# A change to a kernel

A Trainium2 kernel in raw Bass for eight cores. Each change is traced through the code before it is run; then its result is given, and at the end why.

## The inputs

From the reference program:

~~~python
kernel_name = 'mk_adaln_d1_jaxref_r8_c58ec4'
~~~

The reference program's inputs, by name, type and shape, before any split over the cores:

~~~text
L0_attn_x: float32 [8, 512, 128]
L0_attn_wq: float32 [1024, 128]
L0_attn_wk: float32 [1024, 128]
L0_attn_wv: float32 [1024, 128]
L0_attn_wo: float32 [128, 1024]
L0_ffn_g_shared: float32 [128]
L0_ffn_W1_s: float32 [2, 128, 512]
L0_ffn_b1_s: float32 [2, 512]
L0_ffn_W2_s: float32 [2, 512, 128]
L0_ffn_b2_s: float32 [2, 128]
L0_ffn_g_routed: float32 [128]
L0_ffn_W1_r: float32 [8, 128, 512]
L0_ffn_b1_r: float32 [8, 512]
L0_ffn_W2_r: float32 [8, 512, 128]
L0_ffn_b2_r: float32 [8, 128]
L0_ffn_centroids: float32 [128, 8]
L0_c: float32 [8, 128]
L0_wmod: float32 [128, 768]
~~~

## The kernel

This version passes the check below. Parts that the changes do not touch are left out, as marked.

~~~python
from contextlib import ExitStack
import concourse.bass as bass
from concourse import mybir
F32 = mybir.dt.float32
F32R = mybir.dt.float32r
ACT = mybir.ActivationFunctionType
ALU = mybir.AluOpType
AX = mybir.AxisListType
CORES = 8
P = 128
SEQ, C = 512, 128
CHUNKS, DH = 16, 64
PAIRS = CHUNKS // 2
GT = SEQ // CHUNKS
NPOS = GT * CHUNKS
GROUPS = SEQ // GT
QUADS, GQ = SEQ // P, P // GT
IT = NPOS // P
KQ = GQ * IT
TILES = QUADS * KQ
E_S, E_R, HID = 2, 8, 512
E = E_S + E_R
HT = HID // P
TOPK = 2
EPS_LN = 1e-5
EPS_RMS = float(2.0 ** -23)
EULER = 2.718281828459045
RING_S, RING_T, RING_P = 3, 2, 6
RING_H, RING_G, RING_Y, RING_W = 2, 4, 5, 2
EARLY = 7
T_LAG = 5
QK_AT, V_AT, Y_AT = (0, 3, 8, 11), (6, 14), (13, 15, 15, 15)
QK_OUT, QK_LO, V_OUT = 0, 1, 0
PV_AT = (13, 13, 13, 13, 17, 17, 17, 17)
O_AT = 18
TAIL, LAST_TAIL = 32, 77
LAST_PV, LAST_O, LAST_Y = (70, 73), 73, 75
LAST = 97
HALF_SEQ = SEQ // 2
E_HALVED = 6
HALF_TWO = (0, HALF_SEQ)
UNITS = ([(e, h, t, HALF_SEQ) for t in HALF_TWO for e in range(E_HALVED) for h in range(HT)]
         + [(e, h, 0, SEQ) for e in range(E_HALVED, E - 1) for h in range(HT)]
         + [(E - 1, h, t, HALF_SEQ) for t in HALF_TWO for h in range(HT)])
NU, NA = len(UNITS), E_HALVED * HT
MOD_AT, MOD_STEP, WARM, KEEP_WARM = 3, 2, 8, 5
SPLIT_PLAN = ((9, 33), (34, 38), (39, 43), (44, 45), (46, 48), (49, 51), (52, 53), (54, 56), (68, 73), (82, 83), (84, 88))
SPLIT_SLOTS = [k for first, last in SPLIT_PLAN for k in range(first, last)]
COPY_BEHIND = (1, 2, 5)
FIRST_V_AT = (1, 2)
A_AT = (66, 67, 69, 70, 70, 74, 74, 77, 78, 78, 78, 79, 79, 80, 81, 81, 82, 82, 82, 82, 85, 85, 87, 89, 90, 90, 91, 91, 94, 94,
        94, 95, 96)
ROUTE_STEP = 13
W2_LAG, END = 4, 9
GATES_AT = 31
SUMS = 1 + E_R
SUM_AT = (34, 48, 51, 52, 53, 56, 63, 65, 69, 74)
BACK_AT = 70
def end_of(n):
    e = min(n + 1, E - 1)
    return max(u for u in range(NU) if UNITS[u][0] == e and (n != SUMS - 1 or UNITS[u][2] == 0))
def sum_of(e):
    return max(0, e - E_S + 1)
def chain(eng, sem):
    seen = [0]
    def link(ins):
        seen[0] += 1
        ins.then_inc(sem, 1)
        eng.wait_ge(sem, seen[0])
    return link
def program(nc, dram):
    with ExitStack() as ctx:
        sem = lambda name: ctx.enter_context(nc.semaphore(name))
        sb = lambda name, shape, dt=F32: ctx.enter_context(nc.sbuf_tensor("t_" + name, shape, dt))
        psum = lambda name: ctx.enter_context(nc.psum_tensor(name, [P, 512], F32))
        ident, lower = sb("ident", [P, P]), sb("lower", [P, E_R, E_R])
        x, hT, hTq = sb("x", [P, QUADS, C]), sb("hT", [P, QUADS, P]), sb("hTq", [P, QUADS, P])
        mod = sb("mod", [P, 4, C])
        modT = sb("modT", [P, 3])
        unH, unL = sb("unH", [P, SEQ], F32R), sb("unL", [P, SEQ], F32R)
        wq, wk, wv, wo = (sb(name, [P, CHUNKS * DH]) for name in ("wq", "wk", "wv", "wo"))
        raw = sb("raw", [P, RING_W, 2, HID])
        b1, b2T, cent, g2 = sb("b1", [P, E * HT]), sb("b2T", [P, E]), sb("cent", [P, E_R]), sb("g2", [P, 2])
        b2s = sb("b2s", [P, 1])
        centH, centL = sb("centH", [P, E_R], F32R), sb("centL", [P, E_R], F32R)
        w_early = {name: sb("e" + name, [P, EARLY, HID], F32R) for name in ("w1H", "w1L", "w2H", "w2L")}
        cT, ec, sc = sb("cT", [P, 1]), sb("ec", [P, 1]), sb("sc", [P, 1])
        wmod = raw[:].rearrange("p r k n -> p (r k n)")[:, 0:6 * C]
        stats, mv, rstd = sb("stats", [P, 6]), sb("mv", [P, QUADS, 2]), sb("rstd", [P, QUADS])
        sign, signT = sb("sign", [P, 2, C]), sb("signT", [P, 1])
        Q, KH, KL = (sb(name, [P, 2, GQ, NPOS], F32R) for name in ("Q", "KH", "KL"))
        V = sb("V", [P, 2, GQ, IT, DH])
        prob = sb("prob", [P, RING_P, NPOS])
        PT = sb("PT", [P, GQ, IT, NPOS])
        O = sb("O", [P, PAIRS, P])
        nmax, den, rden = (sb(name, [P, RING_P]) for name in ("nmax", "den", "rden"))
        xq, uq, unq, gu = (sb(name, [P, C]) for name in ("xq", "uq", "unq", "gu"))
        sq, scB = unq, gu
        mv2, rstd2, ms, rr, inv = sb("mv2", [P, 2]), sb("rstd2", [P, 1]), sb("ms", [P, 1]), sb("rr", [P, 1]), sb("inv", [P, 1])
        euler, minus_half = sb("euler", [P, E_R]), sb("minus_half", [P, 1])
        neg_logit, score = sb("neg_logit", [P, QUADS, E_R]), sb("score", [P, QUADS, E_R])
        total, rank, gate = sb("total", [P, 1]), sb("rank", [P, E_R]), sb("gate", [P, QUADS, E_R])
        higher, same = sb("higher", [P, E_R, E_R]), sb("same", [P, E_R, E_R])
        gT = sb("gT", [P, SEQ])
        gates = nc.dram_tensor("gates", (E_R, SEQ), F32, kind="Internal").ap()
        GH, GL = KH[:, 1], KL[:, 1]
        acc = PT[:, 3, 3, :]
        def part(n):
            return PT[:, n // IT, n % IT, :]
        w_late = (Q[:, 0], KH[:, 0], KL[:, 0])
        W_PARTS = ("w1H", "w1L", "w2H", "w2L")
        def weights(name, e):
            return w_early[name][:, e, :] if e < EARLY else w_late[e - EARLY][:, W_PARTS.index(name), :]
        bank_s = [psum("bank_s%d" % i) for i in range(RING_S)]
        bank_t = [psum("bank_t%d" % i) for i in range(RING_T)]
        bank_o, bank_qkv, bank_yu = psum("bank_o"), psum("bank_qkv"), psum("bank_yu")
        VW = IT * DH
        ps_y, ps_u = bank_yu[:, 0:C], bank_yu[:, C:2 * C]
        first_k, first_q = (bank_s[0], bank_s[1], bank_s[2], bank_qkv), (bank_yu, bank_o)
        first_v = (bank_t[1][:, 0:VW], bank_t[1][:, VW:2 * VW], bank_o[:, 0:VW], bank_o[:, VW:2 * VW])
        ps_mod, ps_modT, ps_z = bank_yu, bank_t[1][:, 0:2], bank_t[0]
        bank_h, bank_y = (bank_s[0], bank_s[1]), (bank_t[0], bank_t[1], bank_o, bank_s[2], bank_qkv)
        bank_x, bank_back = bank_yu, (bank_yu, bank_t[0])
        c_loaded, small_loaded = sem("c_loaded"), sem("small_loaded")
        wmod_loaded = [sem("wmod_loaded%d" % i) for i in range(2)]
        x_loaded = [sem("x_loaded%d" % q) for q in range(QUADS)]
        wk_loaded = [sem("wk_loaded%d" % i) for i in range(2)]
        wq_loaded, hq_ready, wv_loaded, wo_loaded = sem("wq_loaded"), sem("hq_ready"), sem("wv_loaded"), sem("wo_loaded")
        expert_loaded = [sem("expert_loaded%d" % i) for i in range(RING_W)]
        const_ready, exp_c, silu_ready, modT_done, modT_ready, mod_done, mod_out, wo_ready = map(sem, (
            "const_ready", "exp_c", "silu_ready", "modT_done", "modT_ready", "mod_done", "mod_out", "wo_ready"))
        mv_ready, rstd_ready, z_ready, zT_done, h_ready = map(sem, (
            "mv_ready", "rstd_ready", "z_ready", "zT_done", "h_ready"))
        first_k_done, qk_done, part_hi, part_lo, k_copied, v_done, v_ready = map(sem, (
            "first_k_done", "qk_done", "part_hi", "part_lo", "k_copied", "v_done", "v_ready"))
        s_done, max_done, exp_done, rden_done, p_scaled, t_done, t_out, pv_done, o_dve, o_act, y_done = map(sem, (
            "s_done", "max_done", "exp_done", "rden_done", "p_scaled", "t_done", "t_out", "pv_done", "o_dve", "o_act",
            "y_done"))
        x_new, mv2_ready, rstd2_ready, u_ready, ms_ready, rr_ready, un_ready, x_out = map(sem, (
            "x_new", "mv2_ready", "rstd2_ready", "u_ready", "ms_ready", "rr_ready", "un_ready", "x_out"))
        unT_done, un_hi, un_lo, logit_done, logit_out, score_exp, cent_ready = map(sem, (
            "unT_done", "un_hi", "un_lo", "logit_done", "logit_out", "score_exp", "cent_ready"))
        w_split, h_done, g_ready, g_hi, g_lo, w2_done, y_gated, acc_done = map(sem, (
            "w_split", "h_done", "g_ready", "g_hi", "g_lo", "w2_done", "y_gated", "acc_done"))
        gate_ready, gT_done, gT_out, gate_out, back_done, res_ready, stored = map(sem, (
            "gate_ready", "gT_done", "gT_out", "gate_out", "back_done", "res_ready", "stored"))
        gates_stored, gate_loaded = sem("gates_stored"), [sem("gate_loaded%d" % i) for i in range(2)]
        dve_chain, pool_chain = sem("dve_chain"), sem("pool_chain")
        HALF = (slice(0, DH), slice(DH, P))
        def wait(eng, s, count):
            if count > 0:
                eng.wait_ge(s, count)
        def by_group(rows, bank):
            return bank[rows, :].rearrange("p (c g t) -> p c g t", c=4, g=GQ)
        def into_groups(buf, rows, par, half, odd):
            v = buf[rows, par, :, :].rearrange("p g (c o t) -> p o c g t", o=2, t=GT)
            return v[:, odd, 4 * half:4 * half + 4]
        def o_half(m, p, odd):
            slot = (2 * p + m) % GQ
            return (O[HALF[odd], :, slot * GT:(slot + 1) * GT],
                    bank_o[HALF[m], :].rearrange("p (c o t) -> p o c t", o=2, t=GT)[:, odd])
        def qk_bank(quad, f):
            return first_q[f - 2] if quad == 0 else bank_qkv
        def v_bank(quad, slot):
            return first_v[slot] if quad == 0 else bank_qkv[:, slot % 2 * VW:(slot % 2 + 1) * VW]
        def tail_quad(k, offset):
            if k == LAST_TAIL + offset:
                return QUADS - 1
            q, r = divmod(k - TAIL - offset, KQ)
            return q if r == 0 and 0 <= q < QUADS - 1 else None
        def out_pair(k):
            if k == LAST_O:
                return GROUPS // 2 - 1
            p, r = divmod(k - O_AT, 8)
            return p if r == 0 and 0 <= p < GROUPS // 2 - 1 else None
        def units_at(k):
            return [u for u, at in enumerate(A_AT) if at == k]
        def y_bank(s, t0):
            return bank_y[(s + (s == SUMS - 1 and t0 > 0)) % RING_Y]
        def g_buffer(u):
            return prob[:, (TILES + u % RING_G) % RING_P, 0:UNITS[u][3]]
        LATE_UNITS = range(len(A_AT), NU + END)
        def pe_qk(pe, quad, f):
            w, half = (wk, wq)[f // 2], f % 2
            if quad == 0:
                pe.wait_ge(wq_loaded, 16)
            else:
                if quad > 1 or f > 1:
                    pe.wait_ge(v_ready, GQ * quad + f - f % 2)
                if f % 2:
                    pe.wait_ge(part_lo, 2 * (4 * quad + f))
            pe.wait_ge(*((h_ready, quad + 1) if f < 2 else (hq_ready, quad + 1)))
            for c in range(4):
                pair = 4 * half + c
                mm = pe.matmul(qk_bank(quad, f)[:, c * P:(c + 1) * P], w[:, pair * P:(pair + 1) * P], (hT, hTq)[f // 2][:, quad, :],
                               start=True, stop=True)
            mm.then_inc(qk_done, 1)
        def pe_first_k(pe, n):
            half, odd = divmod(n, 2)
            if odd == 0:
                pe.wait_ge(wk_loaded[half], 16)
            pe.wait_ge(h_ready, 1)
            for c in range(4):
                chunk = 2 * (4 * half + c) + odd
                for m in range(2):
                    mm = pe.matmul(first_k[n][HALF[m], c * P:(c + 1) * P], wk[:, chunk * DH:(chunk + 1) * DH],
                                   hT[:, 0, :], start=True, stop=True, tile_position=(0, m * DH))
            mm.then_inc(first_k_done, 1)
        def pe_v(pe, quad, slot):
            if quad == 0 and slot == 0:
                pe.wait_ge(wv_loaded, 16)
            if quad == 0 and slot == 2:
                pe.wait_ge(part_lo, 8)
            if quad and slot % 2 == 0:
                pe.wait_ge(part_lo, 2 * (4 * quad + slot) + 4)
            rows = wv[:].rearrange("p (a c d) -> p c a d", c=4, d=DH)
            for c in range(4):
                mm = pe.matmul(v_bank(quad, slot)[c * GT:(c + 1) * GT, :], hT[:, quad, slot * GT:(slot + 1) * GT],
                               rows[:, c], start=True, stop=True, tile_position=(0, c * GT))
            mm.then_inc(v_done, 1)
        def pe_score(pe, k):
            if k < TILES:
# ... lines 223 to 232 left out
                for part in (KH, KL):
                    mm = pe.matmul(bank_s[k % RING_S][:], Q[:, par, slot, i * P:(i + 1) * P], part[:, par, slot, :],
                                   start=(part is KH), stop=(part is KL))
                mm.then_inc(s_done, 1)
        def pe_turn(pe, k):
            kt = k - T_LAG
            if 0 <= kt < TILES:
                if kt == 0:
                    pe.wait_ge(h_ready, QUADS)
                if kt == 1:
                    pe.wait_ge(v_ready, 2)
                pe.wait_ge(p_scaled, kt + 1)
                wait(pe, t_out, kt - RING_T + 1)
                for a in range(IT):
                    mm = pe.transpose(bank_t[kt % RING_T][:, a * P:(a + 1) * P],
                                      prob[:, kt % RING_P, a * P:(a + 1) * P], ident[:])
                mm.then_inc(t_done, 1)
        def pe_values(pe, k):
            quad, kq = divmod(k, KQ)
            if quad + 1 < QUADS and kq in V_AT:
                for slot in range(2):
                    pe_v(pe, quad + 1, 2 * V_AT.index(kq) + slot)
        def pe_products(pe, k):
            for j, at in enumerate(PV_AT):
                p, r = divmod(k - at, 8)
                if r == 0 and 0 <= p < GROUPS // 2 - 1:
                    pe_pv(pe, p, j)
                if k == LAST_PV[j // IT]:
                    pe_pv(pe, GROUPS // 2 - 1, j)
        def pe_project(pe, k):
            quad, kq = divmod(k, KQ)
            if quad + 1 < QUADS and kq in QK_AT:
                pe_qk(pe, quad + 1, QK_AT.index(kq))
        def pe_out(pe, k):
            quad, kq = k // KQ - 1, k % KQ
            last = k == LAST_Y
            if last:
                quad = QUADS - 1
            elif not (kq in Y_AT and 0 <= quad < QUADS - 1):
                return
            if last or kq == Y_AT[0]:
# ... lines 274 to 277 left out
            for c in range(PAIRS):
                if last or kq == Y_AT[c // 2]:
                    mm = pe.matmul(ps_y, O[:, c, :], wo[:, c * C:(c + 1) * C], start=(c == 0), stop=(c == PAIRS - 1),
                                   skip_group_check=True)
            if last or kq == Y_AT[-1]:
                mm.then_inc(y_done, 1)
        def pe_tail(pe, k):
            quad = tail_quad(k, 6)
            if quad is not None:
                pe.wait_ge(un_ready, quad + 1)
                wait(pe, logit_out, quad)
                pe.transpose(ps_u, unq[:], ident[:]).then_inc(unT_done, 1)
            quad = tail_quad(k, 9)
            if quad is not None:
# ... lines 292 to 295 left out
                for n, (un, ce) in enumerate(((unH, centH), (unL, centH), (unH, centL))):
                    mm = pe.matmul(ps_u[:, 0:E_R], un[:, cols], ce[:], start=(n == 0), stop=(n == 2),
                                   skip_group_check=True)
                mm.then_inc(logit_done, 1)
        def pe_slot(pe, k):
            pe_score(pe, k)
            pe_values(pe, k)
            pe_turn(pe, k)
            pe_products(pe, k)
            pe_tail(pe, k)
            pe_project(pe, k)
            pe_out(pe, k)
            for u in units_at(k):
                pe_unit(pe, u)
        def pe_pv(pe, p, j):
# ... lines 311 to 318 left out
            for m in range(2):
                g = 2 * p + m
                mm = pe.matmul(bank_o[HALF[m], cols], V[:, (g // GQ) % 2, g % GQ, a, :], PT[:, g % GQ, a, cols],
                               start=(a == 0), stop=(a == IT - 1), tile_position=(0, m * DH), skip_group_check=True)
            if j == 7:
                mm.then_inc(pv_done, 1)
        def pe_unit(pe, u):
            if u < NU:
# ... lines 327 to 332 left out
                if u == NA:
                    pe.wait_ge(un_lo, QUADS)
                wait(pe, g_ready, u - RING_H + 1)
                for n_pass, (w, un) in enumerate((("w1H", unH), ("w1H", unL), ("w1L", unH))):
                    mm = pe.matmul(bank_h[u % RING_H][:, 0:n], weights(w, e)[:, h * P:(h + 1) * P], un[:, t0:t0 + n],
                                   start=(n_pass == 0), stop=(n_pass == 2))
                mm.then_inc(h_done, 1)
                if u == GATES_AT:
                    pe.wait_ge(gate_ready, QUADS)
                    for q in range(QUADS):
                        mm = pe.transpose(bank_x[0:E_R, q * P:(q + 1) * P], gate[:, q, :], ident[:])
                    mm.then_inc(gT_done, 1)
            v = u - W2_LAG
            if 0 <= v < NU:
# ... lines 347 to 362 left out
                for n_pass, (w, g) in enumerate((("w2H", GH), ("w2H", GL), ("w2L", GH))):
                    mm = pe.matmul(y_bank(s, t0)[:, t0:t0 + n], weights(w, e)[:, h * P:(h + 1) * P],
                                   g[:, v % RING_G, 0:n], start=bool(first and n_pass == 0),
                                   stop=bool(closes and n_pass == 2), skip_group_check=True)
                mm.then_inc(w2_done, 1)
        def back_at(q):
            return bank_back[q // 2][:, q % 2 * P:(q % 2 + 1) * P]
        def pe_back(pe, half):
            if half == 0:
                pe.wait_ge(gT_out, 1)
                pe.wait_ge(acc_done, E_R - 2)
                pe.wait_ge(y_gated, SUMS - 1)
            for n, rows in enumerate((acc, part(SUMS - 2), part(SUMS - 1))):
                if n == 2:
                    pe.wait_ge(y_gated, SUMS + half)
                for q in range(2 * half, 2 * half + 2):
                    mm = pe.matmul(back_at(q), rows[:, q * P:(q + 1) * P], ident[:], start=(n == 0 and q % 2 == 0),
                                   stop=(n == 2), is_transpose=True, skip_group_check=True)
            mm.then_inc(back_done, 1)
        def act_qk(act, quad, f):
            for odd in range(2):
                act.wait_ge(qk_done, 4 * quad + f - 1)
                act.activation(into_groups((KH, Q)[f // 2], HALF[0], quad % 2, f % 2, odd),
                               by_group(HALF[odd], qk_bank(quad, f)), ACT.Copy).then_inc(part_hi, 1)
        def act_score(act, k):
            if k < TILES:
                act.wait_ge(max_done, k + 1)
                wait(act, t_done, k - RING_P + 1)
                r = k % RING_P
                act.activation(prob[:, r, :], bank_s[k % RING_S][:], ACT.Exp, bias=nmax[:, r:r + 1],
                               accum_out=den[:, r:r + 1]).then_inc(exp_done, 1)
        def act_project(act, k):
            quad, kq = divmod(k - QK_OUT, KQ)
            if 0 <= quad and quad + 1 < QUADS and kq in QK_AT:
                act_qk(act, quad + 1, QK_AT.index(kq))
        def act_turn(act, k):
            kt = k - T_LAG
            if 0 <= kt < TILES:
                g, i = divmod(kt, IT)
                act.wait_ge(t_done, kt + 1)
                if i == 0:
                    wait(act, pv_done, g // 2 - 1)
                act.activation(PT[:, g % GQ, :, i * P:(i + 1) * P],
                               bank_t[kt % RING_T][:].rearrange("p (a q) -> p a q", a=IT), ACT.Copy).then_inc(t_out, 1)
        def act_out(act, k):
            p = out_pair(k)
            if p is not None:
                act.wait_ge(pv_done, p + 1)
                wait(act, y_done, p // 2)
                for odd in range(2):
                    o, sums = o_half(1, p, odd)
                    act.activation(o, sums, ACT.Copy).then_inc(o_act, 1)
        def act_first_k(act, n):
            act.wait_ge(first_k_done, n + 1)
            act.activation(into_groups(KH, slice(0, P), 0, *divmod(n, 2)), by_group(slice(0, P), first_k[n]), ACT.Copy
                           ).then_inc(part_hi, 1)
        def act_slot(act, k):
            act_out(act, k)
            act_turn(act, k)
            act_project(act, k)
            act_score(act, k)
            quad = tail_quad(k, 3)
            if quad is not None:
                act.wait_ge(u_ready, quad + 1)
                act.activation(sq[:], uq[:], ACT.Square, accum_out=ms[:]).then_inc(ms_ready, 1)
            quad = tail_quad(k, 7)
            if quad is not None:
                act.wait_ge(unT_done, quad + 1)
                act.activation(unH[:, quad * P:(quad + 1) * P], ps_u, ACT.Copy).then_inc(un_hi, 1)
            if k == TILES + 1:
                act.preload_act_table_set("gelu_and_others")
            for u in units_at(k):
                act_unit(act, u)
# ... lines 436 to 456 left out
        def dve_qk(dve, quad, f, odd):
            dve.wait_ge(part_hi, 2 * (4 * quad + f) + odd + 1)
            hi, lo = ((KH, KL), (Q, Q))[f // 2]
            dve.tensor_tensor(into_groups(lo, HALF[f // 2], quad % 2, f % 2, odd), by_group(HALF[odd], qk_bank(quad, f)),
                              into_groups(hi, HALF[0], quad % 2, f % 2, odd), ALU.subtract).then_inc(part_lo, 1)
        def dve_first_k(dve, n):
            dve.wait_ge(part_hi, n + 1)
            dve.tensor_tensor(into_groups(KL, slice(0, P), 0, *divmod(n, 2)), by_group(slice(0, P), first_k[n]),
                              into_groups(KH, slice(0, P), 0, *divmod(n, 2)), ALU.subtract).then_inc(part_lo, 1)
        def dve_v(dve, quad, slot):
            dve.wait_ge(v_done, GQ * quad + slot - slot % 2 + 2)
            wait(dve, pv_done, 2 * (quad - 2) + slot // 2 + 1)
            dve.tensor_copy(V[:, quad % 2, slot, :, :], v_bank(quad, slot).rearrange("p (a d) -> p a d", d=DH)
                            ).then_inc(v_ready, 1)
        def dve_slot(dve, link, k):
            p = out_pair(k)
            if p is not None:
                dve.wait_ge(pv_done, p + 1)
                wait(dve, y_done, p // 2)
                for odd in range(2):
                    o, sums = o_half(0, p, odd)
                    dve.tensor_copy(o, sums).then_inc(o_dve, 1)
            if k < TILES:
                r = k % RING_P
                dve.wait_ge(s_done, k + 1)
                dve.tensor_reduce(nmax[:, r:r + 1], bank_s[k % RING_S][:], AX.X, ALU.max, negate=True
                                  ).then_inc(max_done, 1)
            quad, kq = divmod(k - QK_LO, KQ)
            if 0 <= quad and quad + 1 < QUADS and kq in QK_AT:
                for odd in range(2):
                    dve_qk(dve, quad + 1, QK_AT.index(kq), odd)
            quad, kq = divmod(k - V_OUT, KQ)
            if 0 <= quad and quad + 1 < QUADS and kq in V_AT:
                for slot in range(2):
                    dve_v(dve, quad + 1, 2 * V_AT.index(kq) + slot)
            if 1 <= k <= TILES:
                r = (k - 1) % RING_P
                dve.wait_ge(exp_done, k)
                dve.reciprocal(rden[:, r:r + 1], den[:, r:r + 1]).then_inc(rden_done, 1)
            dve_tail(dve, link, k)
            for u in units_at(k):
                dve_unit(dve, u)
# ... lines 499 to 560 left out
                dve.wait_ge(score_exp, quad + 1)
                link(dve.tensor_scalar(mine, mine, 1.0, None, ALU.add))
                link(dve.reciprocal(mine, mine))
            if step == 1:
                dve.tensor_reduce(total[:], mine, AX.X, ALU.add)
                dve.tensor_tensor(higher[:], other, this, ALU.is_gt)
                link(dve.tensor_tensor(same[:], other, this, ALU.is_equal))
                link(dve.tensor_tensor(same[:], same[:], lower[:], ALU.mult))
            if step == 2:
                link(dve.tensor_tensor(higher[:], higher[:], same[:], ALU.add))
                dve.reciprocal(total[:], total[:])
                link(dve.tensor_reduce(rank[:], higher[:], AX.X, ALU.add))
            if step == 3:
                link(dve.scalar_tensor_tensor(out=rank[:], in0=rank[:], scalar=TOPK - 0.5, in1=mine, op0=ALU.is_lt,
                                              op1=ALU.mult))
                dve.tensor_scalar(gate[:, quad, :], rank[:], total[:], None, ALU.mult).then_inc(gate_ready, 1)
        def dve_unit(dve, u):
            v = u - 1
            if 0 <= v < NU:
                n = UNITS[v][3]
                dve.wait_ge(g_hi, v + 1)
                dve.tensor_tensor(GL[:, v % RING_G, 0:n], g_buffer(v), GH[:, v % RING_G, 0:n], ALU.subtract
                                  ).then_inc(g_lo, 1)
            if u in SUM_AT:
                n = SUM_AT.index(u)
                s, cols = min(n, SUMS - 1), slice(0, SEQ)
                if n >= SUMS - 1:
                    cols = slice((n - SUMS + 1) * HALF_SEQ, (n - SUMS + 2) * HALF_SEQ)
                dve.wait_ge(w2_done, end_of(n) + 1)
                out, y = part(s)[:, cols], y_bank(s, cols.start)[:, cols]
                if s == 0:
                    ins = dve.tensor_scalar(out, y, b2s[:], modT[:, 2:3], ALU.add, ALU.mult)
                else:
                    dve.wait_ge(gate_out, s)
                    ins = dve.scalar_tensor_tensor(out=out, in0=y, scalar=b2T[:, E_S + s - 1:E_S + s], in1=out,
                                                   op0=ALU.add, op1=ALU.mult)
                ins.then_inc(y_gated, 1)
        def dve_back(dve, half):
            quads = slice(2 * half, 2 * half + 2)
            dve.wait_ge(back_done, half + 1)
            dve.tensor_tensor(x[:, quads, :], bank_back[half][:, 0:HALF_SEQ].rearrange("p (q c) -> p q c", c=C),
                              x[:, quads, :], ALU.add).then_inc(res_ready, 1)
        def split_step(pool, i):
            e, step = divmod(i, 5)
            w1, w2 = raw[:, e % RING_W, 0, :], raw[:, e % RING_W, 1, :]
            if e == EARLY and step == 0:
                pool.wait_ge(s_done, (QUADS - 1) * KQ)
            if step == 0:
                pool.wait_ge(expert_loaded[e % RING_W], 32 * (e // RING_W + 1))
                k = 0 if e < E_S else 1
                split_link(pool.tensor_scalar(w1, w1, g2[:, k:k + 1], 1.0, ALU.mult, ALU.mult))
            if step == 1:
                split_link(pool.tensor_scalar(weights("w1H", e), w1, 1.0, 0.0, ALU.mult, ALU.add))
            if step == 2:
                pool.tensor_tensor(weights("w1L", e), w1, weights("w1H", e), ALU.subtract).then_inc(w_split, 1)
            if step == 3:
                split_link(pool.tensor_scalar(weights("w2H", e), w2, 1.0, 0.0, ALU.mult, ALU.add))
            if step == 4:
                pool.tensor_tensor(weights("w2L", e), w2, weights("w2H", e), ALU.subtract).then_inc(w_split, 1)
        pool_links = []
        def split_link(ins):
            pool_links[0](ins)
        def pool_slot(pool, k):
            kt = k - 1
            if 0 <= kt < TILES:
                r = kt % RING_P
                pool.wait_ge(rden_done, kt + 1)
                pool.tensor_scalar(prob[:, r, :], prob[:, r, :], rden[:, r:r + 1], 1.0, ALU.mult, ALU.mult
                                   ).then_inc(p_scaled, 1)
            quad = tail_quad(k, 1)
            if quad is not None:
                pool.wait_ge(mv2_ready, quad + 1)
                pool_links[0](pool.tensor_scalar(rstd2[:], mv2[:, 1:2], EPS_LN, 1.0, ALU.add, ALU.mult))
                pool.tensor_tensor(rstd2[:], rstd2[:], minus_half[:], ALU.pow).then_inc(rstd2_ready, 1)
            quad = tail_quad(k, 4)
            if quad is not None:
                pool.wait_ge(ms_ready, quad + 1)
                pool_links[0](pool.tensor_scalar(rr[:], ms[:], C * EPS_RMS, 1.0, ALU.add, ALU.mult))
                pool.tensor_tensor(rr[:], rr[:], minus_half[:], ALU.pow).then_inc(rr_ready, 1)
                pool_links[0](pool.tensor_tensor(gu[:], uq[:], mod[:, 3, :], ALU.mult))
                pool.tensor_tensor(x[:, quad, :], xq[:], gu[:], ALU.add).then_inc(x_out, 1)
            quad = tail_quad(k, 11)
            if quad is not None:
                pool.wait_ge(logit_out, quad + 1)
                pool.tensor_tensor(score[:, quad, :], euler[:], neg_logit[:, quad, :], ALU.pow).then_inc(score_exp, 1)
            if k in SPLIT_SLOTS:
                split_step(pool, SPLIT_SLOTS.index(k))
        def load_expert(eng, e):
            w1, w2, i = ("w1s", "w2s", e) if e < E_S else ("w1r", "w2r", e - E_S)
            done = expert_loaded[e % RING_W]
            eng.dma_start(raw[:, e % RING_W, 0, :], dram[w1][i]).then_inc(done, 16)
            eng.dma_start(raw[:, e % RING_W, 1, :].rearrange("p (h c) -> p h c", h=HT),
                          dram[w2][i].rearrange("(h p) c -> p h c", p=P)).then_inc(done, 16)
        def copy_keys(sp, quad):
            for half in range(2):
                for buf, ready in ((KH, part_hi), (KL, part_lo)):
                    sp.wait_ge(ready, 2 * (4 * quad + half) + 2)
                    cols = slice(8 * half * GT, 8 * (half + 1) * GT)
                    sp.dma_start(buf[HALF[1], quad % 2, :, cols].bitcast(F32),
                                 buf[HALF[0], quad % 2, :, cols].bitcast(F32)).then_inc(k_copied, 16)
        block = ctx.enter_context(nc.Block())
        @block.sync
        def _(sp):
            xr = dram["x"].rearrange("(q p) c -> p q c", p=P)
            sp.dma_start(x[:, 0, :], xr[:, 0, :]).then_inc(x_loaded[0], 16)
            sp.dma_start(wmod[:, 0:2 * C], dram["wmod"][:, 0:2 * C]).then_inc(wmod_loaded[0], 16)
            for i in range(2):
                cols = slice(i * 4 * P, (i + 1) * 4 * P)
                sp.dma_start(wk[:, cols], dram["wkT"][:, cols]).then_inc(wk_loaded[i], 16)
            sp.dma_start(wq[:], dram["wqT"]).then_inc(wq_loaded, 16)
            sp.dma_start(wv[:], dram["wvT"]).then_inc(wv_loaded, 16)
            sp.dma_start(wmod[:, 2 * C:], dram["wmod"][:, 2 * C:]).then_inc(wmod_loaded[1], 16)
            for name, t in (("cent", cent), ("g2", g2), ("b1", b1), ("b2T", b2T)):
                sp.dma_start(t[:], dram[name]).then_inc(small_loaded, 16)
            sp.dma_start(wo[:], dram["woT"]).then_inc(wo_loaded, 16)
            sp.wait_ge(mod_done, 2)
            for e in range(E):
                if e >= RING_W:
                    sp.wait_ge(w_split, 2 * (e - RING_W + 1))
                load_expert(sp, e)
                if e in COPY_BEHIND:
                    copy_keys(sp, COPY_BEHIND.index(e) + 1)
            sp.wait_ge(gT_out, 1)
            sp.dma_start(gates, gT[0:E_R, :]).then_inc(gates_stored, 16)
            sp.wait_ge(gates_stored, 16)
            for s in range(1, SUMS):
                sp.dma_start(part(s), gates[s - 1, :].partition_broadcast(P)).then_inc(gate_loaded[(s - 1) // 4], 16)
            out = dram["out"].rearrange("(q p) c -> p q c", p=P)
            for i in range(2):
                half = slice(i * QUADS // 2, (i + 1) * QUADS // 2)
                sp.wait_ge(res_ready, i + 1)
                sp.dma_start(out[:, half, :], x[:, half, :]).then_inc(stored, 16)
            sp.wait_ge(stored, 32)
        @block.tensor
        def _(pe):
            pe.wait_ge(const_ready, 1)
            for i in range(WARM):
                pe.matmul(bank_s[0][:, 0:P], ident[:], ident[:], start=True, stop=True)
            pe.wait_ge(silu_ready, 1)
            pe.wait_ge(wmod_loaded[0], 16)
            for k in range(2):
                mm = pe.matmul(ps_modT[:, k:k + 1], wmod[:, k * C:(k + 1) * C], sc[:], start=True, stop=True)
            mm.then_inc(modT_done, 1)
            pe.wait_ge(z_ready, 1)
            pe.transpose(ps_z[:, 0:P], hT[:, 0, :], ident[:]).then_inc(zT_done, 1)
            for i in range(KEEP_WARM):
                pe.matmul(bank_s[0][:, 0:P], ident[:], ident[:], start=True, stop=True)
            for n in range(4):
                pe_first_k(pe, n)
            for f in range(2, 4):
                pe_qk(pe, 0, f)
            pe.wait_ge(z_ready, QUADS)
            for q in range(1, QUADS):
                mm = pe.transpose(ps_z[:, q * P:(q + 1) * P], hT[:, q, :], ident[:])
            mm.then_inc(zT_done, 1)
            for k in range(LAST):
                pe_slot(pe, k)
                if k in FIRST_V_AT:
                    for slot in range(2):
                        pe_v(pe, 0, 2 * FIRST_V_AT.index(k) + slot)
                if k == MOD_AT:
                    pe.wait_ge(wmod_loaded[1], 16)
                    pe.wait_ge(silu_ready, 2)
                    pe.matmul(ps_mod[:], scB[:], wmod[:, 2 * C:6 * C], start=True, stop=True).then_inc(mod_done, 1)
                if k == MOD_AT + MOD_STEP:
                    pe.wait_ge(mod_out, 1)
                    pe.matmul(ps_mod[:, 0:1], wmod[:, 5 * C:6 * C], sc[:], start=True, stop=True).then_inc(mod_done, 1)
            for u in LATE_UNITS:
                if u == BACK_AT:
                    pe_back(pe, 0)
                pe_unit(pe, u)
            pe_back(pe, 1)
        @block.scalar
        def _(act):
            act.preload_act_table_set("exp_and_others")
            act.dma_start(cT[:], dram["cT"]).then_inc(c_loaded, 16)
            xr = dram["x"].rearrange("(q p) c -> p q c", p=P)
            for q in range(1, QUADS):
                act.dma_start(x[:, q, :], xr[:, q, :]).then_inc(x_loaded[q], 16)
            act.wait_ge(c_loaded, 16)
            act.activation(ec[:], cT[:], ACT.Exp, scale=-1.0).then_inc(exp_c, 1)
            act.wait_ge(modT_ready, 1)
            for q in range(QUADS):
                act.wait_ge(zT_done, min(q, 1) + 1)
                act.activation(hT[:, q, :], ps_z[:, q * P:(q + 1) * P], ACT.Identity, scale=modT[:, 1:2],
                               bias=modT[:, 0:1]).then_inc(h_ready, 1)
                if q == 0:
                    for n in range(4):
                        act_first_k(act, n)
                    for f in range(2, 4):
                        act_qk(act, 0, f)
            for k in range(LAST):
                act_slot(act, k)
                if k == MOD_AT:
                    act.wait_ge(mod_done, 1)
                    act.activation(mod[:].rearrange("p k c -> p (k c)"), ps_mod[:], ACT.Copy).then_inc(mod_out, 1)
                if k == MOD_AT + MOD_STEP:
                    act.wait_ge(mod_done, 2)
                    act.activation(modT[:, 2:3], ps_mod[:, 0:1], ACT.Copy).then_inc(mod_out, 1)
            for u in LATE_UNITS:
                act_unit(act, u)
        @block.vector
        def _(dve):
            link = chain(dve, dve_chain)
            def statistics(q):
                dve.wait_ge(x_loaded[q], 16)
                wait(dve, mv_ready, q)
                link(dve.bn_stats(stats[:], x[:, q, :]))
                dve.bn_aggr(mv[:, q, :], stats[:]).then_inc(mv_ready, 1)
            def normalized(q):
                dve.wait_ge(mv_ready, q + 1)
                dve.wait_ge(rstd_ready, q + 1)
                dve.tensor_scalar(hT[:, q, :], x[:, q, :], mv[:, q, 0:1], rstd[:, q:q + 1], ALU.subtract, ALU.mult
                                  ).then_inc(z_ready, 1)
            statistics(0)
            dve.wait_ge(exp_c, 1)
            link(dve.tensor_scalar(ec[:], ec[:], 1.0, None, ALU.add))
            link(dve.reciprocal(ec[:], ec[:]))
            dve.tensor_tensor(sc[:], ec[:], cT[:], ALU.mult).then_inc(silu_ready, 1)
            normalized(0)
            dve.wait_ge(modT_done, 1)
            dve.tensor_copy(modT[:, 0:1], ps_modT[:, 0:1])
            dve.tensor_scalar(modT[:, 1:2], ps_modT[:, 1:2], 1.0, None, ALU.add).then_inc(modT_ready, 1)
            statistics(1)
            dve.wait_ge(silu_ready, 1)
            dve.tensor_copy(scB[:], sc[:].to_broadcast([P, P])).then_inc(silu_ready, 1)
            statistics(2)
            dve_first_k(dve, 0)
            dve_first_k(dve, 1)
            statistics(3)
            dve_first_k(dve, 2)
            dve_first_k(dve, 3)
            for q in range(1, QUADS):
                normalized(q)
            for f in range(2, 4):
                for odd in range(2):
                    dve_qk(dve, 0, f, odd)
            for k in range(LAST):
                dve_slot(dve, link, k)
                if k in FIRST_V_AT:
                    for slot in range(2):
                        dve_v(dve, 0, 2 * FIRST_V_AT.index(k) + slot)
                if 0 <= k - MOD_AT - MOD_STEP - 1 < 8:
                    dve_mod(dve, link, k - MOD_AT - MOD_STEP - 1)
                if k == MOD_AT + 12:
                    dve.wait_ge(small_loaded, 64)
                    link(dve.tensor_copy(centH[:], cent[:]))
                    dve.tensor_tensor(centL[:], cent[:], centH[:], ALU.subtract).then_inc(cent_ready, 1)
                    dve.tensor_tensor(b2s[:], b2T[:, 0:1], b2T[:, 1:2], ALU.add)
            for u in LATE_UNITS:
                if u == BACK_AT:
                    dve_back(dve, 0)
                dve_unit(dve, u)
            dve_back(dve, 1)
        @block.gpsimd
        def _(pool):
            link = chain(pool, pool_chain)
            pool_links.append(link)
            link(pool.memset(ident[:], 0.0))
            pool.affine_select(out=ident[:], in_=ident[:], compare_op=ALU.not_equal, fill=1.0, base=0,
                               pattern=[[-1, P]], channel_multiplier=1).then_inc(const_ready, 1)
            link(pool.memset(minus_half[:], -0.5))
            def scaled(q):
                pool.wait_ge(h_ready, q + 1)
                pool.tensor_scalar(hTq[:, q, :], hT[:, q, :], float(DH) ** -0.5, 1.0, ALU.mult, ALU.mult
                                   ).then_inc(hq_ready, 1)
            for q in range(QUADS):
                if q == 1:
                    scaled(0)
                pool.wait_ge(mv_ready, q + 1)
                link(pool.tensor_scalar(rstd[:, q:q + 1], mv[:, q, 1:2], EPS_LN, 1.0, ALU.add, ALU.mult))
                pool.tensor_tensor(rstd[:, q:q + 1], rstd[:, q:q + 1], minus_half[:], ALU.pow).then_inc(rstd_ready, 1)
            for q in range(1, QUADS):
                scaled(q)
            link(pool.memset(lower[:], 1.0))
            pool.affine_select(out=lower[:], in_=lower[:], compare_op=ALU.is_gt, fill=0.0, base=0,
                               pattern=[[1, E_R], [-1, E_R]], channel_multiplier=0)
            pool.memset(euler[:], EULER)
            for k in range(LAST):
                pool_slot(pool, k)
            for s in range(1, SUMS):
                if s % 4 == 1:
                    pool.wait_ge(gate_loaded[s // 4], 64)
                pool.tensor_scalar(part(s), part(s), modT[:, 2:3], 1.0, ALU.mult, ALU.mult).then_inc(gate_out, 1)
            for s in range(1, SUMS - 2):
                pool.wait_ge(y_gated, s + 1)
                wait(pool, acc_done, s - 1)
                pool.tensor_tensor(acc, part(0) if s == 1 else acc, part(s), ALU.add).then_inc(acc_done, 1)
def kernel(L0_attn_x, L0_attn_wq, L0_attn_wk, L0_attn_wv, L0_attn_wo, L0_ffn_g_shared, L0_ffn_W1_s, L0_ffn_b1_s,
           L0_ffn_W2_s, L0_ffn_b2_s, L0_ffn_g_routed, L0_ffn_W1_r, L0_ffn_b1_r, L0_ffn_W2_r, L0_ffn_b2_r,
           L0_ffn_centroids, L0_c, L0_wmod):
    import numpy as np
    import concourse.bacc as bacc
    from concourse.bass_utils import run_bass_kernel_spmd
    a = lambda v: np.asarray(v)
    shared = {
        "wqT": a(L0_attn_wq).T, "wkT": a(L0_attn_wk).T, "wvT": a(L0_attn_wv).T,
        "woT": a(L0_attn_wo).T.reshape(PAIRS, P, C).transpose(1, 0, 2).reshape(P, PAIRS * C),
        "wmod": a(L0_wmod),
        "g2": np.stack([a(L0_ffn_g_shared), a(L0_ffn_g_routed)], axis=1),
        "w1s": a(L0_ffn_W1_s), "w2s": a(L0_ffn_W2_s), "w1r": a(L0_ffn_W1_r), "w2r": a(L0_ffn_W2_r),
        "b1": np.concatenate([a(L0_ffn_b1_s), a(L0_ffn_b1_r)]).reshape(E * HT, P).T,
        "b2T": np.concatenate([a(L0_ffn_b2_s), a(L0_ffn_b2_r)]).T, "cent": a(L0_ffn_centroids),
    }
    shared = {k + "_dram": np.ascontiguousarray(v) for k, v in shared.items()}
    rows, cond = a(L0_attn_x), a(L0_c)
    maps = [dict(shared, x_dram=np.ascontiguousarray(rows[b]), cT_dram=np.ascontiguousarray(cond[b:b + 1].T))
            for b in range(CORES)]
    nc = bacc.Bacc("TRN2", target_bir_lowering=False, num_devices=1)
    dram = {k[:-5]: nc.dram_tensor(k, v.shape, F32, kind="ExternalInput").ap() for k, v in maps[0].items()}
    dram["out"] = nc.dram_tensor("out_dram", (SEQ, C), F32, kind="ExternalOutput").ap()
    program(nc, dram)
    r = run_bass_kernel_spmd(nc, maps, core_ids=list(range(CORES)))
    return np.stack([r.results[b]["out_dram"] for b in range(CORES)])
~~~

## The check

Each version is built for the chip and then run in the instruction-level simulator with its race detector on. The run must end, and the outputs must be finite and agree with the reference within bounds. A version can fail by a data race, a semaphore race, a deadlock, NaN or inf, wrong values, a read of memory that it has not written, or a refusal by the build. The simulator fills memory that was never written with NaN and refuses most reads of bytes that still belong to an earlier tile. The race detector takes semaphore waits and drains, with what follows from them, as order. Queue order serves between TensorE's matmuls and transposes, except in the row-tile case below; on another engine it does not order a compute instruction's write after an earlier compute instruction's read, whatever the distance. It also counts as data races, when nothing orders them, two engines on one PSUM bank and 32-partition quadrant, reads included; two matmuls from different row tiles of one tiling mode into one bank and quadrant; and two Pool instructions in which different Q7 cores both read or both write the same 16 partitions, the cores being counted from each operand's start partition. A wait on an engine's compute instruction covers its earlier compute instructions. Most reads of SBUF or PSUM bytes last written under another tensor's name are refused, padding included.

## Change 1, to the kernel above

~~~diff
--- before.py
+++ after.py
@@ -47,7 +47,7 @@
 SPLIT_PLAN = ((9, 33), (34, 38), (39, 43), (44, 45), (46, 48), (49, 51), (52, 53), (54, 56), (68, 73), (82, 83), (84, 88))
 SPLIT_SLOTS = [k for first, last in SPLIT_PLAN for k in range(first, last)]
 COPY_BEHIND = (1, 2, 5)
-FIRST_V_AT = (1, 2)
+FIRST_V_AT, X_AT, Z_AT = (1, 2), 1, 3
 A_AT = (66, 67, 69, 70, 70, 74, 74, 77, 78, 78, 78, 79, 79, 80, 81, 81, 82, 82, 82, 82, 85, 85, 87, 89, 90, 90, 91, 91, 94, 94,
         94, 95, 96)
 ROUTE_STEP = 13
@@ -668,6 +668,8 @@
                 cols = slice(i * 4 * P, (i + 1) * 4 * P)
                 sp.dma_start(wk[:, cols], dram["wkT"][:, cols]).then_inc(wk_loaded[i], 16)
             sp.dma_start(wq[:], dram["wqT"]).then_inc(wq_loaded, 16)
+            for q in range(1, QUADS):
+                sp.dma_start(x[:, q, :], xr[:, q, :]).then_inc(x_loaded[q], 16)
             sp.dma_start(wv[:], dram["wvT"]).then_inc(wv_loaded, 16)
             sp.dma_start(wmod[:, 2 * C:], dram["wmod"][:, 2 * C:]).then_inc(wmod_loaded[1], 16)
             for name, t in (("cent", cent), ("g2", g2), ("b1", b1), ("b2T", b2T)):
@@ -709,12 +711,14 @@
                 pe_first_k(pe, n)
             for f in range(2, 4):
                 pe_qk(pe, 0, f)
-            pe.wait_ge(z_ready, QUADS)
-            for q in range(1, QUADS):
-                mm = pe.transpose(ps_z[:, q * P:(q + 1) * P], hT[:, q, :], ident[:])
-            mm.then_inc(zT_done, 1)
+            pe.wait_ge(z_ready, 2)
+            pe.transpose(ps_z[:, P:2 * P], hT[:, 1, :], ident[:]).then_inc(zT_done, 1)
             for k in range(LAST):
                 pe_slot(pe, k)
+                if k == Z_AT:
+                    pe.wait_ge(z_ready, QUADS)
+                    for q in range(2, QUADS):
+                        pe.transpose(ps_z[:, q * P:(q + 1) * P], hT[:, q, :], ident[:]).then_inc(zT_done, 1)
                 if k in FIRST_V_AT:
                     for slot in range(2):
                         pe_v(pe, 0, 2 * FIRST_V_AT.index(k) + slot)
@@ -734,23 +738,24 @@
         def _(act):
             act.preload_act_table_set("exp_and_others")
             act.dma_start(cT[:], dram["cT"]).then_inc(c_loaded, 16)
-            xr = dram["x"].rearrange("(q p) c -> p q c", p=P)
-            for q in range(1, QUADS):
-                act.dma_start(x[:, q, :], xr[:, q, :]).then_inc(x_loaded[q], 16)
             act.wait_ge(c_loaded, 16)
             act.activation(ec[:], cT[:], ACT.Exp, scale=-1.0).then_inc(exp_c, 1)
             act.wait_ge(modT_ready, 1)
-            for q in range(QUADS):
-                act.wait_ge(zT_done, min(q, 1) + 1)
+            def modulated(q):
+                act.wait_ge(zT_done, q + 1)
                 act.activation(hT[:, q, :], ps_z[:, q * P:(q + 1) * P], ACT.Identity, scale=modT[:, 1:2],
                                bias=modT[:, 0:1]).then_inc(h_ready, 1)
-                if q == 0:
-                    for n in range(4):
-                        act_first_k(act, n)
-                    for f in range(2, 4):
-                        act_qk(act, 0, f)
+            modulated(0)
+            for n in range(4):
+                act_first_k(act, n)
+            for f in range(2, 4):
+                act_qk(act, 0, f)
+            modulated(1)
             for k in range(LAST):
                 act_slot(act, k)
+                if k == Z_AT:
+                    for q in range(2, QUADS):
+                        modulated(q)
                 if k == MOD_AT:
                     act.wait_ge(mod_done, 1)
                     act.activation(mod[:].rearrange("p k c -> p (k c)"), ps_mod[:], ACT.Copy).then_inc(mod_out, 1)
@@ -781,22 +786,25 @@
             dve.wait_ge(modT_done, 1)
             dve.tensor_copy(modT[:, 0:1], ps_modT[:, 0:1])
             dve.tensor_scalar(modT[:, 1:2], ps_modT[:, 1:2], 1.0, None, ALU.add).then_inc(modT_ready, 1)
-            statistics(1)
             dve.wait_ge(silu_ready, 1)
             dve.tensor_copy(scB[:], sc[:].to_broadcast([P, P])).then_inc(silu_ready, 1)
-            statistics(2)
             dve_first_k(dve, 0)
             dve_first_k(dve, 1)
-            statistics(3)
+            statistics(1)
             dve_first_k(dve, 2)
             dve_first_k(dve, 3)
-            for q in range(1, QUADS):
-                normalized(q)
+            normalized(1)
             for f in range(2, 4):
                 for odd in range(2):
                     dve_qk(dve, 0, f, odd)
             for k in range(LAST):
                 dve_slot(dve, link, k)
+                if k == X_AT:
+                    for q in range(2, QUADS):
+                        statistics(q)
+                if k == X_AT + 1:
+                    for q in range(2, QUADS):
+                        normalized(q)
                 if k in FIRST_V_AT:
                     for slot in range(2):
                         dve_v(dve, 0, 2 * FIRST_V_AT.index(k) + slot)
@@ -824,20 +832,26 @@
                 pool.wait_ge(h_ready, q + 1)
                 pool.tensor_scalar(hTq[:, q, :], hT[:, q, :], float(DH) ** -0.5, 1.0, ALU.mult, ALU.mult
                                    ).then_inc(hq_ready, 1)
-            for q in range(QUADS):
-                if q == 1:
-                    scaled(0)
+            def deviation(q):
                 pool.wait_ge(mv_ready, q + 1)
                 link(pool.tensor_scalar(rstd[:, q:q + 1], mv[:, q, 1:2], EPS_LN, 1.0, ALU.add, ALU.mult))
                 pool.tensor_tensor(rstd[:, q:q + 1], rstd[:, q:q + 1], minus_half[:], ALU.pow).then_inc(rstd_ready, 1)
-            for q in range(1, QUADS):
-                scaled(q)
+            deviation(0)
+            scaled(0)
+            deviation(1)
+            scaled(1)
             link(pool.memset(lower[:], 1.0))
             pool.affine_select(out=lower[:], in_=lower[:], compare_op=ALU.is_gt, fill=0.0, base=0,
                                pattern=[[1, E_R], [-1, E_R]], channel_multiplier=0)
             pool.memset(euler[:], EULER)
             for k in range(LAST):
                 pool_slot(pool, k)
+                if k == X_AT:
+                    for q in range(2, QUADS):
+                        deviation(q)
+                if k == Z_AT + 1:
+                    for q in range(2, QUADS):
+                        scaled(q)
             for s in range(1, SUMS):
                 if s % 4 == 1:
                     pool.wait_ge(gate_loaded[s // 4], 64)
~~~

### Trace

1. The diff, in order.
- Constants: X_AT = 1 and Z_AT = 3 are added beside FIRST_V_AT.
- Sync: loads of x quads 1..3 join the sync queue after wq, on x_loaded[1..3].
- Tensor: of quads 1 to 3, before the slots only quad 1 is transposed into ps_z (bank_t[0]) columns 128:256, with one zT_done increment. Quads 2 and 3 move behind slot 3, each with its own zT_done increment.
- Scalar: the x loads leave. `modulated(q)` waits zT_done q+1. Quads 0 and 1 run before the slots, quads 2 and 3 after slot 3.
- Vector: statistics(1) moves between the first_k subtractions, and normalized(1) follows them. statistics(2,3) run after slot 1, normalized(2,3) after slot 2.
- Pool: deviation(0), scaled(0), deviation(1), scaled(1) come first. deviation(2,3) run after slot 1, scaled(2,3) after slot 4.

2. Loads. Each x_loaded[q] gets exactly one DMA of 16, and `dve.wait_ge(x_loaded[q], 16)` still stands in statistics. `xr` is already defined in the sync block, and its removal from scalar leaves no later use there. Each x[:, q, :] has one loader, as before.

3. Does the start deadlock?
- Pool scaled(0) needs h_ready 1. modulated(0) gives it after zT_done 1, which needs z_ready 1, from normalized(0), from deviation(0), which stands ahead.
- Pool deviation(1) then needs mv_ready 2 from statistics(1), behind dve_first_k(1). That needs part_hi 2 from scalar, which needs first_k_done 2; the tensor queue supplies it with h_ready 1.
- normalized(1) gives z_ready 2. The tensor queue reaches that wait after pe_qk(0,2) and pe_qk(0,3), which need hq_ready 1, already given by scaled(0).
- Scalar reaches modulated(1) after qk_done 1 and 2, and zT_done 2 frees it. Pool scaled(1) then passes on h_ready 2.
No cycle appears in the printed lines.

4. Slots 0 to 5, same question.
- Vector slot 1 takes exp_done 1 and gives rden_done 1, so Pool slot 1 passes before deviation(2). statistics(2,3) bring mv_ready to 3 and 4, and deviation brings rstd_ready to 3 and 4.
- After slot 2 vector issues normalized(2,3), so z_ready becomes 4. The tensor wait after slot 3 closes there.
- pe_qk(1,1) in slot 3 needs part_lo 10. The first quad gives 4 + 4 = 8, and dve_qk(1,0) in vector slot 1 gives 9 and 10.
- pe_turn(0) in slot 5 needs h_ready 4, issued by scalar after its slot 3.
- Pool slot 4 needs rden_done 4 from vector slot 4, which does not depend on scaled(2).
- hq_ready 2 is needed in slot 8 and is given early; hq_ready 3 is needed only for quad 2, in slot 24.
Part of pe_score is left out; the printed waits show no loop.

5. Statistics and hT. `wait(dve, mv_ready, q)` guards the shared stats tile between quads, and link guards bn_stats before bn_aggr. normalized(q) waits both mv_ready and rstd_ready at q+1. The transpose of hT quad 2 or 3 waits z_ready 4, and the in-place scalar write waits that quad's zT_done. The Pool read waits h_ready q+1. These hold.

6. bank_t[0] around quads 0 and 1. The quad 1 transpose writes the bank that modulated(0) read. pe_first_k has `pe.wait_ge(h_ready, 1)` before it, so that read is complete. The slot 3 transposes write the bank that modulated(1) read. pe_project in slot 0 calls pe_qk(1,0), which waits h_ready 2, so that pair closes as well.

7. bank_t[0] towards slot 5. pe_turn(0) writes it after h_ready 4, so the reads of modulated(2) and modulated(3) are complete. First V products use bank_t[1] and bank_o; pe_turn(1) waits v_ready 2. ps_mod is bank_yu, untouched by the moved transposes.

8. bank_t[0] between quads 2 and 3. The tensor queue issues `pe.transpose(ps_z[:, q * P:(q + 1) * P], hT[:, q, :], ident[:]).then_inc(zT_done, 1)` for q = 2, columns 256:384, zT_done = 3. It then issues q = 3, columns 384:512, zT_done = 4, with no wait between. Scalar runs modulated(2) with `act.wait_ge(zT_done, q + 1)`, value 3, and reads columns 256:384. Can that read meet the q = 3 write?
- ps_z is one 2 KiB bank: 512 fp32 columns on 128 partitions. Both accesses touch all four quadrants.
- A wait for 3 covers the q = 2 transpose and earlier tensor work, not the following one.
- The tensor engine does not wait for h_ready 3 before writing quad 3.
- The scalar queue has no other wait between its slot 3 and this read that could stand for zT_done 4: act_slot(3) waits only on score and project counts that need nothing from the transposes.
The Trainium skill's PSUM page states that two engines on one bank and quadrant collide even at disjoint columns, and that the guard goes by bank and quadrant, not by address. The removed lines had one increment after all three transposes, so zT_done 2 formerly implied that every write of the bank was over. The per-quad increment drops that order. The pair is unordered on every schedule that the waits allow, and the natural timing, with both transposes back to back, puts them close together.

9. Counts on zT_done: increments come only from the tensor engine, in order, as 1, 2, 3, 4, and scalar waits for 1, 2, 3, 4. No different increment can satisfy a wait, so this is no semaphore race. Operands keep their earlier forms and memories; no tile is added, so no space or legality question arises.

10. Weighing. Values would be right if the accesses did not collide, and no hang was found. What remains is the tensor write of bank_t[0] columns 384:512 against the scalar read of columns 256:384 after only zT_done 3. The race detector counts that as a data race on a PSUM bank, and it is the expected first failure.

Verdict before the run: it fails with a data race (chance of passing: 4 in 100).

### Result

The version failed with a data race.

~~~text
PsumBankConflict: PSUM bank conflict (core 0): Activation READ(bank_t0) and the earlier PE WRITE(bank_t0) both use PSUM bank 3, partitions 0-31, and nothing orders them: the earlier instruction is PE instruction #91 and engine Activation is only synchronized with PE instructions through #90.
Prior Instruction I-252 :  PE Matmult out=[dt.float32@bank_t0_set+384:[[512, 128], [1, 128]]] in=[dt.float32@t_ident_set:[[128, 128], [1, 128]], dt.float32@t_hT_set+384:[[512, 128], [1, 128]]] start_tensor_calc=True stop_tensor_calc=True is_transpose=True tile_size=(128, 128) tile_position=(0, 0)  update:S[zT_done]++1
Current Instruction I-1841 : ACT Activation wait:S[zT_done]>=3 out=[dt.float32@t_hT_set+256:[[512, 128], [1, 128]]] in=[dt.float32@bank_t0_set+256:[[512, 128], [1, 128]], dt.float32@t_modT_set:[[3, 128], [1, 1]], dt.float32@t_modT_set+1:[[3, 128], [1, 1]], 0] func=ActivationFunctionType.Identity  update:S[h_ready]++1
~~~

## Trying a fix

Step 8 already found this fault. PE instruction #91 is the transpose into `bank_t0` columns 384:512; the Activation reading columns 256:384 waits `zT_done` >= 3, so it knows PE only through #90. Both quads of slot 3 must wait for 4, the count after the bank's last write.

~~~diff
--- before.py
+++ after.py
@@ -743,5 +743,5 @@
             act.wait_ge(modT_ready, 1)
             def modulated(q):
-                act.wait_ge(zT_done, q + 1)
+                act.wait_ge(zT_done, q + 1 if q < 2 else QUADS)
                 act.activation(hT[:, q, :], ps_z[:, q * P:(q + 1) * P], ACT.Identity, scale=modT[:, 1:2],
                                bias=modT[:, 0:1]).then_inc(h_ready, 1)
~~~

With the wait for 4, both slot 3 transposes are complete before scalar reads bank_t[0] for quad 2. Quads 0 and 1 keep waits 1 and 2, each ending at its only transpose. No deadlock is added: the quad 3 transpose needs z_ready 4 and nothing from h_ready 3. The remaining risk is a second fault hidden by the first, perhaps resting on left-out score lines; the printed orders around bank_t[0], bank_qkv and the score banks hold. Chance of passing: 90 in 100.

The patched version passed the check.

The run confirms that waiting for `zT_done` 4 before both slot 3 reads orders them after both writes; the patched version was not run on a chip. It cures the fault and keeps the moved loads, statistics and transposes. It gives up only the overlap of the quad 2 read with the quad 3 transpose, which the bank forbids. Another place to mend is the tensor loop: one increment behind it, with matching waits.

## Why change 1 failed

The deciding rule, from the Trainium skill's PSUM page and the check's text, is that two engines may not use one bank and quadrant at once, reads included, even at different addresses. Before the change, the one increment behind the loop let no scalar read of quads 1 to 3 begin before the last transpose.

The fault counts on a chip as well. The same page measures a TensorE write against a ScalarE read raising `PSUM_COLLISION` when the two overlap, mostly with wrong data for the reader. This kernel on a chip is not run.

The trace in hindsight. The trace's forecast was right, and step 8 decided it. Recounted and correct: `part_lo` 8 after the first quad and 10 for slot 3, `hq_ready` 2 at slot 8 and 3 at slot 24, and `qk_done` 4 for the slot 3 projection, which precedes the transposes. Step 4 rested partly on left-out lines of `pe_score`. The patched version's pass settles, for the simulator, the doubts about deadlock in steps 3 and 4 and the order of the reads before the slot 3 writes in step 6, since it keeps those lines.

To carry over. When one completion increment behind several PE writes to a single PSUM bank is split into one per write, check whether another engine's wait for an early count lets it touch that bank, in a 32-partition quadrant that a later write also touches, while that write is still open, even at other columns.
